# A change to a kernel

A Trainium2 kernel in raw Bass. Each change is traced through the code before it is run; then its result is given, and at the end why.

## The inputs

From the reference program:

~~~python
kernel_name = 'mk_metaformer_d4_conv_nchw256_r4_1cf09a'
~~~

The reference program's inputs, by name, type and shape:

~~~text
x: float32 [16, 64, 16, 16]
L0_conv_conv_up_w: float32 [32, 64, 3, 3]
L0_conv_conv_up_b: float32 [32]
L0_conv_centroids: float32 [32, 64]
L0_conv_upfc_w: float32 [64, 2048]
L0_conv_upfc_b: float32 [64]
L0_conv_t1_w: float32 [64, 128, 1, 1]
L0_conv_t1_b: float32 [64]
L0_conv_t2_w: float32 [64, 64, 1, 1]
L0_conv_t2_b: float32 [64]
L0_ffn_attention_mask: float32 [8, 1, 1, 1024]
L0_ffn_wr: float32 [64, 1]
L0_ffn_br: float32 [1]
L0_ffn_w1: float32 [64, 256]
L0_ffn_b1: float32 [256]
L0_ffn_w2: float32 [256, 64]
L0_ffn_b2: float32 [64]
L1_conv_w1: float32 [32, 64]
L1_conv_w2: float32 [64, 32]
L1_conv_w_enc: float32 [1, 64]
L1_conv_b_enc: float32 [1]
L1_ffn_gate_w: float32 [64, 16]
L1_ffn_gate_b: float32 [16]
L1_ffn_w1: float32 [16, 64, 128]
L1_ffn_w2: float32 [16, 64, 128]
L1_ffn_w3: float32 [16, 128, 64]
L2_conv_wq: float32 [128, 64]
L2_conv_wdw: float32 [64, 1, 3, 3]
L2_conv_wpw: float32 [256, 64]
L2_conv_wout: float32 [64, 128]
L2_conv_bout: float32 [64]
L2_ffn_Wr: float32 [64, 8]
L2_ffn_br: float32 [8]
L2_ffn_ln_g: float32 [8, 64]
L2_ffn_ln_b: float32 [8, 64]
L2_ffn_W1: float32 [8, 64, 256]
L2_ffn_b1: float32 [8, 256]
L2_ffn_W2: float32 [8, 256, 64]
L2_ffn_b2: float32 [8, 64]
L3_conv_w: float32 [64, 64, 3, 3]
L3_ffn_Wr: float32 [64, 8]
L3_ffn_br: float32 [8]
L3_ffn_W1: float32 [8, 64, 128]
L3_ffn_b1: float32 [8, 128]
L3_ffn_W2: float32 [8, 128, 64]
L3_ffn_b2: float32 [8, 64]
L3_ffn_gamma: float32 [64]
L3_ffn_beta: float32 [64]
~~~

## The kernel

This version passes the check below. Parts that the changes do not touch are left out, as marked.

~~~python
from contextlib import ExitStack, contextmanager
import concourse.bass as bass
from concourse import mybir
F32 = mybir.dt.float32
F32R = mybir.dt.float32r
I32 = mybir.dt.int32
ALU = mybir.AluOpType
ACT = mybir.ActivationFunctionType
X_AXIS = mybir.AxisListType.X
P = 128
B, C, H, W = 16, 64, 16, 16
PIX = H * W
TOK = B * PIX
NT = TOK // P
G = 4
TG = NT // G
# ... lines 17 to 24 left out
TOPK0 = PIX // 2 - 1
# ... lines 26 to 30 left out
def build(nc, a, out):
    ctx = ExitStack()
    with ctx:
# ... lines 34 to 75 left out
        ps = ctx.enter_context(nc.psum_tensor("ps", [P, 8, 512], F32))
# ... lines 77 to 81 left out
        X = sb("X", [P, NT, C])
        XIN = sb("XIN", [P, B // 2, PIX])
# ... lines 84 to 106 left out
        convT = [sb(f"convT{i}", [P, 2, PIX], region="early") for i in range(2)]
# ... lines 108 to 138 left out
        mlp_hid = [sb(f"mlp_hid{i}", [P, 2, PIX], region="early") for i in range(2)]
        mlp_out = [sb(f"mlp_out{i}", [P, 2, PIX], region="early") for i in range(2)]
        wr0 = sb("wr0", [P, 1], region="early")
        wr_slide = sb("wr_slide", [P, 2 * B - 2], region="early")
        br0 = sb("br0", [P, 1])
# ... lines 144 to 147 left out
        wl = sb("wl", [B, PIX], region="early")
        wm = sb("wm", [P, NT])
        tk = sb("tk", [B, PIX + 1], region="early")
# ... lines 151 to 241 left out
        conv_copy = [sb(f"conv_copy{i}", [P, 2, PIX], region="last") for i in range(2)]
# ... lines 243 to 267 left out
        gelu_buf = [hid_buf[i // 2][:, (i % 2) * PIX:(i % 2 + 1) * PIX] for i in range(8)]
        sum_copy = [sb(f"sum_copy{i}", [P, PIX], region="last") for i in range(2)]
# ... lines 270 to 290 left out
        vlink, plink = vchain.link, pchain.link
# ... lines 292 to 334 left out
        s_cu, s_t, s_fc = [[sem(f"w_{part}_{step}") for step in ("ps", "copied")] for part in ("cu", "t", "fc")]
        def keep_clock(pe, bank, count, tile=None):
            tile = ones if tile is None else tile
            for _ in range(count):
                pe.matmul(ps[:, bank, 0:P], tile[:, :], tile[:, :], start=True, stop=True)
        def xt_tensor(pe):
            pe.wait_ge(s["ident"], 1)
            keep_clock(pe, 2, 5, ident)
# ... lines 343 to 352 left out
        def w0_tensor(pe):
# ... lines 354 to 363 left out
            keep_clock(pe, 2, 6, ident)
# ... lines 365 to 421 left out
        def ln_norm(act, g, rstd_sem, u_sem, src=X, dst=None, by_dve=TG // 2):
            act.wait_ge(*rstd_sem(g + 1))
            for t in range(by_dve, TG):
                tt = g * TG + t
                last = act.activation(U[:, tt, :] if dst is None else dst[:, t, :], src[:, tt, :], ACT.Identity,
                                      bias=nmr[:, tt:tt + 1], scale=rstd[:, tt:tt + 1])
            last.then_inc(u_sem.sem, 1)
# ... lines 429 to 463 left out
        def ln_norm_vector(dve, g, rstd_sem, u_sem, src=X, dst=None, by_dve=TG // 2):
            if by_dve:
                dve.wait_ge(*rstd_sem(g + 1))
            for t in range(by_dve):
# ... lines 468 to 470 left out
            if by_dve:
# ... lines 472 to 484 left out
        def to_padded(act, bank, xp, qi, done, extra_wait=None):
# ... lines 486 to 490 left out
        sig1 = signals((G, "c0_v c0_var c0_scale c0_xc c0_fs c0_xs c0_lt c0_sub c0_le c0_sa c0_up"),
                       (G, "c0_ft_ps c0_ft c0_xt_ps c0_xp c0_cv_ps c0_cv"),
                       (1, "u_block u_sq u_n2 u_sqrt u_inv u_bc u_share u_tot u_tsq u_upn u_fc u_upv u_v u_vd"),
                       (G, "t_h_ps t_h t_o_ps t_o t_b_ps x1"))
# ... lines 495 to 561 left out
        def c0_scalar(act):
# ... lines 563 to 571 left out
            def conv_out(g):
# ... lines 573 to 575 left out
                for r in range(2):
                    last = act.activation(convT[g % 2][:, r, :], ps[:, 2 + r, 0:PIX], ACT.Identity, bias=b_cu[:, :])
# ... lines 578 to 595 left out
        def c0_tensor(pe):
# ... lines 597 to 606 left out
            def conv(g):
# ... lines 608 to 611 left out
                for step in range(5):
                    for part in range(2):
                        t = 5 * part + step
                        if t == 9:
                            continue
                        dy, dx = t // 3, t % 3
                        for q in range(2):
                            for r in range(2):
                                cols = slice((2 * q + part) * K0, (2 * q + part + 1) * K0)
                                last = pe.matmul(ps[cols, 2 + r, 0:PIX], w_cu_t[half(r), t, :],
                                                 xp[half(r), q, dy:dy + H, dx:dx + W], start=(step == 0), stop=(t in (4, 8)))
                last.then_inc(m["c0_cv_ps"].sem, 1)
            def logits_t(g):
# ... lines 625 to 628 left out
                keep_clock(pe, 6, 2, ident)
# ... lines 630 to 653 left out
            for g in range(G + 1):
# ... lines 655 to 658 left out
                if g == G:
                    keep_clock(pe, 1, 8)
                if g >= 1:
                    pool_up(g - 1)
                    if g == G - 1:
                        keep_clock(pe, 1, 3)
# ... lines 665 to 714 left out
        def u_tensor(pe):
            pe.wait_ge(*m["c0_cv"](G))
            fc_tensor(pe)
            keep_clock(pe, 1, 4)
# ... lines 719 to 724 left out
            keep_clock(pe, 1, 3)
# ... lines 726 to 737 left out
            keep_clock(pe, 1, 4)
# ... lines 739 to 748 left out
        def t_tensor(pe):
            def hidden(g):
                if g >= 2:
                    pe.wait_ge(*m["t_h"](g - 1))
                for r in range(2):
                    for q in range(2):
                        last = pe.matmul(ps[half(q), T_HID[g % 2][r], 0:PIX], t1a_t[half(r), :],
                                         tokP[half(r), (2 * g + q) * PIX:(2 * g + q + 1) * PIX], start=True, stop=True)
                last.then_inc(m["t_h_ps"].sem, 1)
            def outp(g):
# ... lines 759 to 761 left out
                for q in range(2):
                    for r in range(2):
                        last = pe.matmul(ps[half(r), 4 + q, 0:PIX], t2_t[half(q), :], mlp_hid[g % 2][half(q), r, :], start=True, stop=True)
                last.then_inc(m["t_o_ps"].sem, 1)
            def back(g):
                pe.wait_ge(*m["t_o"](g + 1))
                if g >= 2:
                    pe.wait_ge(*m["x1"](g - 1))
# ... lines 770 to 773 left out
                last.then_inc(m["t_b_ps"].sem, 1)
# ... lines 775 to 783 left out
        def t_scalar(act):
            act.wait_ge(*m["u_vd"](1))
            wwait(act, "b_t2")
            def first(g):
# ... lines 788 to 790 left out
                for r in range(2):
                    last = act.activation(mlp_hid[g % 2][:, r, :], ps[:, T_HID[g % 2][r], 0:PIX], ACT.Relu, bias=V[:, g, r:r + 1])
                last.then_inc(m["t_h"].sem, 1)
            def second(g):
                act.wait_ge(*m["t_o_ps"](g + 1))
                if g >= 2:
                    act.wait_ge(*m["t_b_ps"](g - 1))
                for q in range(2):
                    last = act.activation(mlp_out[g % 2][:, q, :], ps[:, 4 + q, 0:PIX], ACT.Relu, bias=b_t2[:, :])
                last.then_inc(m["t_o"].sem, 1)
            first(0)
            first(1)
            for g in range(G):
                second(g)
                if g + 2 < G:
                    first(g + 2)
        def t_vector(dve):
            for g in range(G):
                xs = X[:, g * TG:(g + 1) * TG, :]
                dve.wait_ge(*m["t_b_ps"](g + 1))
                dve.tensor_tensor(xs, xs, ps[:, g % 2, :].rearrange("p (t c) -> p t c", c=C), ALU.add).then_inc(m["x1"].sem, 1)
                ln_stats_of(dve, g, m["x1"], m["f_var"])
        sig2 = signals((G, "f_var f_rstd f_xd f_xu f_u f_yb x2 f_y_ps f_y f_yt_ps f_ft_ps f_ft"),
                       (1, "f_tk_ps f_mask f_mt_ps f_wm"), (2 * NCHUNK, "f_h_ps f_h"))
        m.update(sig2)
        def f_sync(sp):
            for h in range(2):
                wdma(sp, "wr0", wr0[h * C:(h + 1) * C, :], a["L0_ffn_wr"])
            wdma(sp, "wr0", br0[:, :], a["L0_ffn_br"].unsqueeze(0).to_broadcast([P, 1]))
            for h in range(2):
                wdma(sp, "f1", f1_raw[h * C:(h + 1) * C, :], a["L0_ffn_w1"])
            wdma(sp, "f2", b_f1[:, :], a["L0_ffn_b1"].rearrange("(h p) -> p h", p=P))
            wdma(sp, "f2", f2[:, :, :], a["L0_ffn_w2"].rearrange("(h p) o -> p h o", p=P))
            for h in range(2):
                wdma(sp, "b_f2", b_f2[h * C:(h + 1) * C, :], a["L0_ffn_b2"].unsqueeze(1))
        def ln_pool(pool, eps, var_sem, rstd_sem):
            for g in range(G):
                ln_rstd(pool, g, eps, var_sem, rstd_sem)
        def ln_vector(dve, rstd_sem, u_sem, fs_sem, ps_sem, extra=None, by_dve=TG // 2):
            for g in range(G):
                sl = slice(g * TG, (g + 1) * TG)
                ln_norm_vector(dve, g, rstd_sem, u_sem, by_dve=by_dve)
                if g >= 2:
                    dve.wait_ge(*ps_sem(2 * (g - 1)))
                split(dve, tok_split[g % 2], U[:, sl, :], fs_sem)
                if extra:
                    extra(g, sl)
        def ln_tensor(pe, fs_sem, ps_sem, ft_sem, first_wait=(), then=None, fill=None):
            for g in range(G):
                pe.wait_ge(*fs_sem(g + 1))
                if g >= 1:
                    pe.wait_ge(*ft_sem(2 * g))
                else:
                    for sem_, v in first_wait:
                        pe.wait_ge(*sem_(v))
                transpose_tiles(pe, tok_split[g % 2], (0, 1), ps_sem)
                if fill:
                    fill(pe, g)
                if g >= 1 and then:
                    then(g - 1)
            if then:
                pe.wait_ge(*ft_sem(2 * G))
                then(G - 1)
        def ln_scalar(act, rstd_sem, u_sem, ps_sem, ft_sem, first_wait=(), sums=None, by_dve=TG // 2):
            ln_norm(act, 0, rstd_sem, u_sem, by_dve=by_dve)
            for g in range(G):
                if g + 1 < G:
                    ln_norm(act, g + 1, rstd_sem, u_sem, by_dve=by_dve)
                if g == 0:
                    for sem_, v in first_wait:
                        act.wait_ge(*sem_(v))
                for j in (2 * g, 2 * g + 1):
                    act.wait_ge(*ps_sem(j + 1))
                    if sums is None:
                        act.activation(tokT[:, j * CHUNK:(j + 1) * CHUNK], ps[:, j % 2, :], ACT.Copy).then_inc(ft_sem.sem, 1)
                        continue
                    for r in range(2):
                        src, dst = [x.rearrange("p (h r s) -> p r h s", h=2, r=2)[:, r, :, :]
                                    for x in (ps[:, j % 2, :], tokT[:, j * CHUNK:(j + 1) * CHUNK])]
                        last = act.activation(dst, src, ACT.Copy, accum_out=sums[:, 2 * j + r:2 * j + r + 1])
# ... lines 871 to 893 stand in the diff
            dve.scalar_tensor_tensor(tk[:, 0:PIX], tk[:, 0:PIX], -2.9e38, wl[:, :], ALU.is_le, ALU.mult).then_inc(m["f_mask"].sem, 1)
            v_consts(dve)
            dve.wait_ge(*m["f_mt_ps"](1))
            dve.tensor_copy(wm[:, :].rearrange("p (q h r) -> p q h r", h=2, r=2),
                            ps[:, 7, 0:2 * B].rearrange("p (h q r) -> p q h r", h=2, r=2)).then_inc(m["f_wm"].sem, 1)
            dve.wait_ge(*m["f_wm"](1))
            for g in range(G):
                sl = slice(g * TG, (g + 1) * TG)
                dve.wait_ge(*m["f_yt_ps"](g + 1))
                dve.wait_ge(*m["f_u"](g + 1))
                dve.tensor_tensor(Y[:, sl, :], ps[:, YB[g], :].rearrange("p (t c) -> p t c", c=C), bc(wm[:, sl], C),
                                  ALU.mult).then_inc(m["f_yb"].sem, 1)
                dve.wait_ge(*m["f_yb"](g + 1))
                dve.tensor_tensor(X[:, sl, :], X[:, sl, :], Y[:, sl, :], ALU.add).then_inc(m["x2"].sem, 1)
                ln_stats_of(dve, g, m["x2"], m["v_var"])
            ln_norm_vector(dve, G - 1, m["v_rstd"], m["v_u"])
            dve.sem_inc(m["v_last"].sem, 1)
        def f_weights(dve):
            wwait(dve, "wr0")
            vlink(dve.memset(wr_slide[:, :], 0.0))
            for r in range(2):
                rows = slice(r * C, (r + 1) * C)
                last = dve.tensor_copy(wr_slide[rows, B - 2 + r:B - 1 + r], wr0[rows, :])
            last.then_inc(s_wr, 1)
        s_wr = sem("wr_placed")
        def f_scalar(act):
# ... lines 920 to 930 stand in the diff
            def gelu(u):
                for r in range(2):
                    act.wait_ge(*m["f_h_ps"](2 * u + r + 1))
                    if u >= 4:
                        act.wait_ge(*m["f_y_ps"](u // 2 - 1))
                    act.activation(ffn_hid[u % 4][:, r, :], ps[:, HID0[u % 2] + r, :], ACT.Gelu_apprx_tanh,
                                   bias=b_f1[:, u % 2:u % 2 + 1]).then_inc(m["f_h"].sem, 1)
            def move(g):
                act.wait_ge(*m["f_y_ps"](g + 1))
                if g >= 2:
                    act.wait_ge(*m["f_yt_ps"](g - 1))
                act.activation(ffn_outT[g % 2][:, :], ps[:, 4, :], ACT.Identity, bias=b_f2[:, :]).then_inc(m["f_y"].sem, 1)
            for g in range(G + 1):
                if g < G:
                    gelu(2 * g)
                    gelu(2 * g + 1)
                if g >= 1:
                    move(g - 1)
                if g < G:
                    e1_weights_scalar(act, 2 * g)
                    e1_weights_scalar(act, 2 * g + 1)
        HID0 = (2, 0)
        def f_tensor(pe):
            def pairs(g):
# ... lines 955 to 962 stand in the diff
                    keep_clock(pe, g % 2, 2)
                pe.wait_ge(*m["f_xu"](g + 1))
                pe.wait_ge(*m["f_xd"](g + 1))
                for i in range(4):
                    last = pe.transpose(ps[:, g % 2, i * P:(i + 1) * P], pair(U, g * TG + 2 * i), ident[:, :])
                last.then_inc(m["f_ft_ps"].sem, 1)
            def logits(g):
                if g == 0:
                    pe.wait_ge(s_wr, 1)
                pe.wait_ge(*m["f_ft"](g + 1))
                for q in (2 * g, 2 * g + 1):
                    last = pe.matmul(ps[0:B, 7, 0:PIX], wr_slide[:, B - 2 - 2 * q:2 * B - 2 - 2 * q], tokP[:, q * PIX:(q + 1) * PIX],
                                     start=(q == 0), stop=(q == B // 2 - 1))
                if g == G - 1:
                    last.then_inc(m["f_tk_ps"].sem, 1)
            for g in range(G):
                pairs(g)
                if g >= 1:
                    logits(g - 1)
            logits(G - 1)
            wwait(pe, "f2")
            wwait(pe, "f1")
            pe.wait_ge(*m["t_o"](G))
            def hidden(u):
                g, hc = u // 2, u % 2
                for r in range(2):
                    if u >= 2:
                        pe.wait_ge(*m["f_h"](2 * (u - 2) + r + 1))
                    pe.matmul(ps[:, HID0[u % 2] + r, :], f1_raw[half(r), hc * P:(hc + 1) * P],
                              tokP[half(r), g * CHUNK:(g + 1) * CHUNK], start=True, stop=True).then_inc(m["f_h_ps"].sem, 1)
            def outp(g):
                pe.wait_ge(*m["f_h"](4 * g + 4))
                if g >= 1:
                    pe.wait_ge(*m["f_y"](g))
                for hc in range(2):
                    for r in range(2):
                        last = pe.matmul(ps[half(r), 4, :], f2[:, hc, :], ffn_hid[(2 * g + hc) % 4][:, r, :],
                                         start=(hc == 0), stop=(hc == 1))
                last.then_inc(m["f_y_ps"].sem, 1)
            def back(g):
                pe.wait_ge(*m["f_y"](g + 1))
                if g >= 2:
                    pe.wait_ge(*m["f_yb"](g - 1))
                for i in range(4):
                    last = pe.transpose(ps[:, YB[g], i * P:(i + 1) * P], ffn_outT[g % 2][:, i * P:(i + 1) * P], ident[:, :])
                last.then_inc(m["f_yt_ps"].sem, 1)
            hidden(0)
            hidden(1)
            for g in range(G + 1):
                if g + 1 < G:
                    hidden(2 * g + 2)
                    hidden(2 * g + 3)
                if g == G - 1:
                    pe.wait_ge(*m["f_mask"](1))
                    for h in range(2):
                        last = pe.transpose(ps[:, 7, h * B:(h + 1) * B], tk[:, h * P:(h + 1) * P], ident[0:B, 0:B])
                    last.then_inc(m["f_mt_ps"].sem, 1)
                if g < G:
                    outp(g)
                if g >= 1:
                    back(g - 1)
        retire(sig1)
        sig3 = signals((G, "v_var v_rstd v_u v_sb_ps x3"), (2, "v_bits v_band"),
                       (1, "v_last v_ori_ps v_ori v_lg_ps v_a v_y v_h_ps v_h v_s_ps v_s v_w_ps v_w"))
        m.update(sig3)
        def v_sync(sp):
            wdma(sp, "wenc", wenc[:, :], a["L1_conv_w_enc"].rearrange("o c -> c o"))
            wdma(sp, "wenc", b_enc[:, :], a["L1_conv_b_enc"].unsqueeze(0).to_broadcast([C, 1]))
            wdma(sp, "l1w", l1w1_raw[:, :], a["L1_conv_w1"])
            wdma(sp, "l1w", l1w2_raw[:, :], a["L1_conv_w2"])
        def v_iota(pool):
            pool.iota(pidx[:, :], pattern=[[0, 1]], base=0, channel_multiplier=1).then_inc(m["v_bits"].sem, 1)
            pool.iota(rev[:, :], pattern=[[-1, 16]], base=16, channel_multiplier=0,
                      allow_small_or_imprecise_dtypes=True).then_inc(m["v_bits"].sem, 1)
        def v_pool(pool):
            ln_pool(pool, 1e-6, m["v_var"], m["v_rstd"])
        def v_consts(dve):
            dve.wait_ge(*m["v_bits"](2))
            dve.tensor_scalar(pbit[0][:, :], pidx[:, :], 1, None, ALU.bitwise_and)
            vlink(dve.tensor_scalar(pbit[1][:, :], pidx[:, :], 4, None, ALU.logical_shift_right))
            vlink(dve.tensor_scalar(pbit[2][:, :], pbit[1][:, :], 1, None, ALU.bitwise_and))
            scale = 0.5 / (PIX // 4)
# ... lines 1045 to 1088 left out
        def v_scalar(act):
            for g in range(G):
                ln_norm(act, g, m["v_rstd"], m["v_u"], by_dve=TG // 2 if g == G - 1 else 0)
# ... lines 1092 to 1098 left out
        def v_tensor(pe):
# ... lines 1100 to 1104 left out
            for b in range(B):
# ... lines 1106 to 1108 left out
                if b % BG == 0:
                    keep_clock(pe, 3, 6)
# ... lines 1111 to 1118 left out
            keep_clock(pe, 3, 6)
# ... lines 1120 to 1123 left out
            keep_clock(pe, 3, 4)
# ... lines 1125 to 1149 left out
        def router_logits(dve, mm, rts, half, ne, bias, bank, rescale=None):
# ... lines 1151 to 1218 left out
        def add_weighed(pool, mm, pairs, between):
            pool.sem_inc(mm["acc"].sem, 1)
# ... lines 1221 to 1371 left out
        def e1_front(dve, g):
            ln_norm_vector(dve, g, e1["rstd"], e1["xu"], by_dve=E1_BY_DVE[g])
# ... lines 1374 to 1376 left out
        def e1_vector(dve):
# ... lines 1378 to 1380 left out
            dve.sem_inc(mm["m1"].sem, 2)
            dve.sem_inc(mm["w"].sem, 2)
            dve.sem_inc(mm["ta"].sem, 1)
# ... lines 1384 to 1428 left out
        def e1_scalar(act):
            mm = e1
            for g in range(G + 1):
                if g < G:
                    ln_norm(act, g, mm["rstd"], mm["xu"], by_dve=E1_BY_DVE[g])
# ... lines 1434 to 1437 left out
            act.sem_inc(mm["act"].sem, 2)
# ... lines 1439 to 1457 left out
        def e1_tensor(pe):
# ... lines 1459 to 1466 left out
            def fill(pe, g):
                keep_clock(pe, 3, 8 if g == 0 else 3)
            pe.wait_ge(*m["x3"](2))
            keep_clock(pe, 3, 18)
# ... lines 1471 to 1481 left out
            pe.sem_inc(mm["o_ps"].sem, 4)
            pe.sem_inc(mm["t_ps"].sem, 1)
# ... lines 1484 to 1630 left out
        def d_scalar(act):
# ... lines 1632 to 1653 left out
            def kexp(j):
# ... lines 1655 to 1659 left out
                for r in range(2):
                    b = 2 * j + r
                    last = act.activation(k_exp[j % 2][:, r * PIX:(r + 1) * PIX], ps[:, 5, r * PIX:(r + 1) * PIX], ACT.Exp,
# ... lines 1663 to 1684 left out
            for j in range(NCHUNK):
# ... lines 1686 to 1689 left out
                if j % 2 == 1 and j >= 5:
                    ln_norm(act, j // 2 - 2, e2["rstd"], e2["xu"])
        def d_tensor(pe):
# ... lines 1693 to 1743 left out
            def qtr(g):
                if g == G - 1:
                    keep_clock(pe, 0, 8)
# ... lines 1747 to 1751 left out
            keep_clock(pe, 0, 14)
# ... lines 1753 to 1796 left out
            for j in range(NCHUNK):
                if j + 1 < NCHUNK:
                    att(j + 1)
                if j == 0:
                    keep_clock(pe, 0, 3)
# ... lines 1802 to 1876 left out
        def e2_vector(dve):
            mm = e2
            dve.sem_inc(mm["w"].sem, 2)
            dve.sem_inc(mm["ta"].sem, 1)
# ... lines 1881 to 1895 left out
            def chunk(i, prev):
                for p in range(PAIRS2):
# ... lines 1898 to 1904 left out
                    if prev is None:
                        continue
# ... lines 1907 to 1917 left out
        def e2_scalar(act):
            mm = e2
            for g in range(G):
# ... lines 1921 to 1923 left out
                if g + 2 < G:
                    ln_norm(act, g + 2, mm["rstd"], mm["xu"])
            act.wait_ge(*prep["bias"](1))
            act.sem_inc(mm["act"].sem, 4)
# ... lines 1928 to 1941 left out
        def e2_tensor(pe):
            mm = e2
            def fill(pe, g):
                bias_tensor(pe, g)
                if g:
                    keep_clock(pe, 2, 3)
# ... lines 1948 to 1956 left out
            pe.sem_inc(mm["o_ps"].sem, 2)
            pe.sem_inc(mm["t_ps"].sem, 1)
# ... lines 1959 to 1967 left out
            def chunk(i, prev):
                for p in range(PAIRS2):
                    if p == 1 and prev is None:
                        keep_clock(pe, 5, 10)
# ... lines 1972 to 2003 left out
        def q_scalar(act):
# ... lines 2005 to 2011 left out
            def move(g):
# ... lines 2013 to 2015 left out
                for r in range(2):
                    last = act.activation(conv_copy[g % 2][:, r, :], ps[:, 2 + 2 * (g % 2) + r, 0:PIX], ACT.Copy)
                last.then_inc(m["q_cv"].sem, 1)
            act.wait_ge(*m["q_edge"](2))
            padded(0)
            for g in range(G):
                if g + 1 < G:
                    padded(g + 1)
                move(g)
                if g == 0:
                    chunk_norm(act, NCHUNK - 1, m["q_rstd"], m["q_u"])
        def q_tensor(pe):
            pe.wait_ge(*m["q_w"](1))
            def tr(g):
                pe.wait_ge(*m["q_u"](2 * g + 2))
                if g >= 2:
                    pe.wait_ge(*m["q_xp"](g - 1))
                elif g == 0:
                    pe.wait_ge(*e2["act"](4 + NCHUNK * U2))
                for i in range(4):
                    t = g * TG + 2 * i
                    last = pe.transpose(ps[:, g % 2, i * P:(i + 1) * P], U[:, t:t + 2, :].rearrange("p t c -> p (t c)"), ident[:, :])
                last.then_inc(m["q_ft_ps"].sem, 1)
            def conv(g):
                xp = padded_pair[g % 2][:, :, :].rearrange("p q (y x) -> p q y x", x=PADW)
                pe.wait_ge(*m["q_xp"](g + 1))
                if g >= 2:
                    pe.wait_ge(*m["q_cv"](g - 1))
                elif g == 1:
                    pe.wait_ge(*e2["w"](2 + NCHUNK * PAIRS2))
                for t in range(9):
                    dy, dx = t // 3, t % 3
                    for r in range(2):
                        for q in range(2):
                            rows, cols = slice(r * C, (r + 1) * C), slice(q * C, (q + 1) * C)
                            last = pe.matmul(ps[cols, 2 + 2 * (g % 2) + r, 0:PIX], cw_t[rows, t, :],
                                             xp[rows, q, dy:dy + H, dx:dx + W], start=(t == 0), stop=(t == 8))
                last.then_inc(m["q_cv_ps"].sem, 1)
            def back(g):
                pe.wait_ge(*m["q_cv"](g + 1))
                if g >= 2:
                    pe.wait_ge(*m["x7"](g - 1))
                elif g == 1:
                    pe.wait_ge(*e2["ta"](1 + NCHUNK))
                for r in range(2):
                    for h in range(2):
                        dst = ps[:, 6 + g % 2, :].rearrange("p (q h r c) -> p h r q c", q=2, h=2, r=2)[:, h, r, :, :]
                        last = pe.matmul(dst, conv_copy[g % 2][:, r, h * P:(h + 1) * P], ident[:, :], is_transpose=True)
                last.then_inc(m["q_t_ps"].sem, 1)
            tr(0)
            tr(1)
            experts_back(pe, e2, PAIRS2, NCHUNK - 1)
            conv(0)
            for g in range(1, G):
                if g == 1:
                    tr(2)
                conv(g)
                back(g - 1)
                if g == 1:
                    tr(3)
            back(G - 1)
        retire(e2)
        NU = 2 * B
        sig8 = signals((G, "i_var i_rstd i_fs i_u i_xb z_var z_rstd z_u x8 i_ft_ps i_ft"),
                       (1, "i_sum i_mean i_lg_ps i_l i_e i_rw i_ld_ps i_l2 i_e2 i_w i_we i_top i_tr_ps i_tr i_bc_ps i_ready"),
                       (4 + NU, "i_h"), (8 + NU, "i_y_ps"), (NU, "i_h_ps i_ws i_ws2"), (2 + NCHUNK, "i_yc i_t_ps i_z"))
        m.update(sig8)
        CAP = -(-TOK * 5 // 4 // E3)
        def i_sync(sp):
            sp.wait_ge(*m["x5"](G))
            for h in range(2):
                wdma(sp, "i8", wr_8[h * C:(h + 1) * C, :], a["L3_ffn_Wr"])
            wdma(sp, "i8", br_8[:, :], a["L3_ffn_br"].unsqueeze(0).to_broadcast([B, E3]))
            wdma(sp, "i8", gam[:, :], a["L3_ffn_gamma"].unsqueeze(0).to_broadcast([P, C]))
            wdma(sp, "i8", bet[:, :], a["L3_ffn_beta"].unsqueeze(0).to_broadcast([P, C]))
            for h in range(2):
                wdma(sp, "i8", w1_8raw[h * C:(h + 1) * C, :, :], a["L3_ffn_W1"].rearrange("e d f -> d e f"))
            wdma(sp, "i8", w2_8[:, :, :], a["L3_ffn_W2"].rearrange("e f o -> f e o"))
            wdma(sp, "i8", b1_8[:, :], a["L3_ffn_b1"])
            wdma(sp, "i8", b2_8[:, :], a["L3_ffn_b2"])
# ... lines 2096 to 2105 stand in the diff
                ids = pool.value_load(packed[0:1, i // 2:i // 2 + 1], min_val=0, max_val=E3 ** 8 - 1)
                for n in range(4 * (i % 2), 4 * (i % 2) + 4):
                    e = pool.snap((ids >> (3 * n)) & (E3 - 1), min_val=0, max_val=E3 - 1)
                    pool.wait_ge(*m["i_y_ps"](4 * i + 4))
                    u = 4 * i + n % 4
                    pool.tensor_tensor(w2_pick[n][:, :], w2_8[:, bass.ds(e, 1), :].rearrange("p e c -> p (e c)"),
                                       wsel[:, u:u + 1].to_broadcast([P, C]), ALU.mult).then_inc(m["i_ws2"].sem, 1)
            for i in range(NCHUNK):
                picks(i)
                if i in (4, 6):
                    ln_rstd(pool, (i - 4) // 2, 1e-5, m["z_var"], m["z_rstd"])
            for g in (2, 3):
                ln_rstd(pool, g, 1e-5, m["z_var"], m["z_rstd"])
        Z_BY_DVE = (0, 0, TG // 2, TG // 2)
        I_BY_DVE = (0, 0, TG // 2, TG // 2)
        HB, SUM, BACK = (2, 3, 4, 5), (6, 1), (7, 0)
        def i_vector(dve):
            wwait(dve, "i8")
            vlink(dve.memset(mean8[:, :], 0.0))
            for g in range(G):
                dve.wait_ge(*m["i_rstd"](g + 1))
                if not I_BY_DVE[g]:
                    dve.sem_inc(m["i_fs"].sem, 1)
                    continue
                for t in range(I_BY_DVE[g]):
                    tt = g * TG + t
                    last = dve.tensor_scalar(U[:, tt, :], X[:, tt, :], rstd[:, tt:tt + 1], nmr[:, tt:tt + 1], ALU.mult, ALU.add)
                last.then_inc(m["i_fs"].sem, 1)
            dve.wait_ge(*m["i_sum"](1))
            for r in range(2):
                last = dve.tensor_scalar(mean8[half(r), :].rearrange("p (q r) -> p r q", r=2)[:, r, :], ps[half(r), 3, C:C + B // 2],
                                         1.0 / PIX, None, ALU.mult)
            last.then_inc(m["i_mean"].sem, 1)
            dve.wait_ge(*m["i_lg_ps"](1))
            vlink(dve.tensor_tensor(im[0][:, :], ps[0:B, 3, 0:E3], br_8[:, :], ALU.add))
            vlink(dve.tensor_reduce(i1[0][:, :], im[0][:, :], X_AXIS, ALU.max))
            dve.tensor_scalar(im[1][:, :], im[0][:, :], i1[0][:, :], None, ALU.subtract).then_inc(m["i_l"].sem, 1)
            dve.wait_ge(*m["i_e"](1))
            vlink(dve.tensor_reduce(i1[0][:, :], im[2][:, :], X_AXIS, ALU.add))
            vlink(dve.reciprocal(i1[1][:, :], i1[0][:, :]))
            dve.tensor_scalar(im[3][:, :], im[2][:, :], i1[1][:, :], None, ALU.mult).then_inc(m["i_rw"].sem, 1)
            dve.wait_ge(*m["i_ld_ps"](1))
            vlink(dve.tensor_scalar(im[4][:, :], ps[0:B, 3, 0:E3], float(PIX), None, ALU.mult))
            vlink(dve.reciprocal(im[5][:, :], im[4][:, :]))
            vlink(dve.tensor_scalar(im[4][:, :], im[5][:, :], float(CAP), 1.0, ALU.mult, ALU.min))
            vlink(dve.tensor_tensor(im[0][:, :], im[3][:, :], im[4][:, :], ALU.mult))
            vlink(dve.tensor_reduce(i1[0][:, :], im[0][:, :], X_AXIS, ALU.max))
            dve.tensor_scalar(im[1][:, :], im[0][:, :], i1[0][:, :], None, ALU.subtract).then_inc(m["i_l2"].sem, 1)
            dve.wait_ge(*m["i_e2"](1))
            vlink(dve.tensor_reduce(i1[0][:, :], im[2][:, :], X_AXIS, ALU.add))
            vlink(dve.reciprocal(i1[1][:, :], i1[0][:, :]))
            vlink(dve.tensor_scalar(im[3][:, :], im[2][:, :], i1[1][:, :], None, ALU.mult))
            rv = rev[0:B, 0:E3]
            for k in range(2):
                prob = im[3] if k == 0 else im[6]
                vlink(dve.tensor_reduce(i1[2 + k][:, :], prob[:, :], X_AXIS, ALU.max))
                vlink(dve.tensor_scalar(im[4][:, :], prob[:, :], i1[2 + k][:, :], None, ALU.is_equal))
                vlink(dve.tensor_tensor(im[5][:, :], im[4][:, :], rv, ALU.mult))
                vlink(dve.tensor_reduce(i1[1][:, :], im[5][:, :], X_AXIS, ALU.max))
                dve.tensor_scalar(iw[:, k, 0:1], i1[1][:, :], -1.0, 16.0, ALU.mult, ALU.add)
                vlink(dve.tensor_scalar(hot[:, k, :], im[5][:, :], i1[1][:, :], None, ALU.is_equal))
                if k == 0:
                    vlink(dve.scalar_tensor_tensor(im[6][:, :], hot[:, 0, :], -2.0, im[3][:, :], ALU.mult, ALU.add))
            dve.tensor_tensor(i1[0][:, :], i1[3][:, :], i1[2][:, :], ALU.subtract).then_inc(m["i_w"].sem, 1)
            dve.wait_ge(*m["i_we"](1))
            vlink(dve.tensor_scalar(i1[3][:, :], i1[1][:, :], 1.0, None, ALU.add))
            vlink(dve.reciprocal(iw[:, 0, 1:2], i1[3][:, :]))
            vlink(dve.tensor_tensor(iw[:, 1, 1:2], i1[1][:, :], iw[:, 0, 1:2], ALU.mult))
            vlink(dve.tensor_scalar(im[0][:, :], hot[:, 0, :], iw[:, 0, 1:2], None, ALU.mult))
            dve.scalar_tensor_tensor(im[7][:, :], hot[:, 1, :], iw[:, 1, 1:2], im[0][:, :], ALU.mult, ALU.add)
            dve.tensor_tensor(dia[:, :, :, :].rearrange("p b k v -> p b (k v)"), bc(ident[0:B, 0:B], 4),
                              bcm(iw[:, :, :].rearrange("p k v -> p (k v)"), B), ALU.mult).then_inc(m["i_top"].sem, 1)
            dve.wait_ge(*m["i_tr_ps"](1))
            tp = ps[0:E3, 2, :]
            dve.tensor_copy(hotT[:, :, :].rearrange("p k b -> p (k b)"), tp[:, 0:2 * B])
            dve.tensor_copy(dwT[:, :], tp[:, 2 * B:3 * B])
            pairs = ps[:, 2, P:P + 4 * B].rearrange("p (n v) -> p n v", v=2)
            vlink(dve.tensor_tensor(placed[:, :].rearrange("p (a n) -> p a n", n=8), pairs[:, :, 0].rearrange("p (a n) -> p a n", n=8),
                                    bcm(pow8[:, :], 4), ALU.mult))
            vlink(dve.tensor_reduce(packed_f[:, :], placed[:, :].rearrange("p (a n) -> p a n", n=8), X_AXIS, ALU.add))
# ... lines 2186 to 2191 left out
            dve.sem_inc(m["i_z"].sem, 2)
# ... lines 2193 to 2209 left out
            def zout(g):
                sl = slice(g * TG, (g + 1) * TG)
                xc = tok_tmp[g % 2][:, :, :]
                ln_norm_vector(dve, g, m["z_rstd"], m["z_u"], src=U, dst=tok_tmp[g % 2], by_dve=Z_BY_DVE[g])
# ... lines 2214 to 2226 left out
        def i_scalar(act):
# ... lines 2228 to 2230 left out
            ln_norm(act, 0, m["i_rstd"], m["i_u"], by_dve=I_BY_DVE[0])
            for g in range(G):
                if g + 1 < G:
                    ln_norm(act, g + 1, m["i_rstd"], m["i_u"], by_dve=I_BY_DVE[g + 1])
# ... lines 2235 to 2242 left out
            act.sem_inc(m["i_yc"].sem, 2)
            act.sem_inc(m["i_h"].sem, 4)
            def gelu(i):
                for n in range(4):
# ... lines 2247 to 2249 left out
                    act.activation(gelu_buf[4 * (i % 2) + n], ps[:, HB[n], 0:PIX], ACT.Gelu,
                                   bias=b1u[:, k, b:b + 1]).then_inc(m["i_h"].sem, 1)
            def move(i):
                act.wait_ge(*m["i_y_ps"](4 * i + 12))
                act.wait_ge(*m["i_t_ps"](i + 1))
                act.activation(sum_copy[i % 2][:, :], ps[:, SUM[i % 2], 0:PIX], ACT.Identity,
# ... lines 2256 to 2271 left out
            for g in (2, 3):
                act.wait_ge(*m["x8"](g - 1))
                ln_norm(act, g, m["z_rstd"], m["z_u"], src=U, dst=tok_tmp[g % 2], by_dve=Z_BY_DVE[g])
        def i_tensor(pe):
            for g in range(G):
                keep_clock(pe, 4, 3)
                pe.wait_ge(*m["i_u"](g + 1))
                if I_BY_DVE[g]:
                    pe.wait_ge(*m["i_fs"](g + 1))
# ... lines 2281 to 2291 left out
            keep_clock(pe, 4, 3)
# ... lines 2293 to 2297 left out
            keep_clock(pe, 4, 20)
# ... lines 2299 to 2310 left out
            keep_clock(pe, 4, 4)
            pe.wait_ge(*m["i_ready"](1))
            pe.wait_ge(*m["i_ft"](G))
            pe.sem_inc(m["i_y_ps"].sem, 8)
            pe.sem_inc(m["i_t_ps"].sem, 2)
            def hidden(i):
                for n in range(4):
# ... lines 2318 to 2320 left out
                    pe.matmul(ps[:, HB[n], 0:PIX], w1_pick[i % 2][half(r), k, :], tokP[half(r), i * PIX:(i + 1) * PIX],
                              start=True, stop=True).then_inc(m["i_h_ps"].sem, 1)
            def outp(i):
# ... lines 2324 to 2326 left out
                for k in range(2):
                    for r in range(2):
                        first = 4 * (i % 2)
                        pe.matmul(ps[half(r), SUM[i % 2], 0:PIX], w2_pick[first + 2 * r + k][:, :], gelu_buf[first + 2 * k + r], start=(k == 0),
# ... lines 2331 to 2451 left out
~~~

## The check

Each version is built for the chip and then run in the instruction-level simulator with its race detector on. The run must end, and the outputs must be finite and agree with the reference within bounds. A version can fail by a data race, a semaphore race, a deadlock, NaN or inf, wrong values, a read of memory that it has not written, or a refusal by the build. The simulator fills memory that was never written with NaN and refuses most reads of bytes that still belong to an earlier tile. The race detector takes semaphore waits and drains, with what follows from them, as order. Queue order serves between TensorE's matmuls and transposes, except in the row-tile case below; on another engine it does not order a compute instruction's write after an earlier compute instruction's read, whatever the distance. It also counts as data races, when nothing orders them, two engines on one PSUM bank and 32-partition quadrant, reads included; two matmuls from different row tiles of one tiling mode into one bank and quadrant; and two Pool instructions in which different Q7 cores both read or both write the same 16 partitions, the cores being counted from each operand's start partition. A wait on an engine's compute instruction covers its earlier compute instructions. Most reads of SBUF or PSUM bytes last written under another tensor's name are refused, padding included.

## Change 1, to the kernel above

~~~diff
--- before.py
+++ after.py
@@ -871,23 +871,27 @@
                     last.then_inc(ft_sem.sem, 1)
         def f_pool(pool):
             ln_pool(pool, 1e-5, m["f_var"], m["f_rstd"])
+            pool.wait_ge(*m["f_xu"](G))
+            pool.wait_ge(*m["f_xd"](G))
             for g in range(G):
                 sl = slice(g * TG, (g + 1) * TG)
-                pool.wait_ge(*m["f_xu"](g + 1))
-                pool.wait_ge(*m["f_xd"](g + 1))
                 pool.tensor_tensor(X[:, sl, :], X[:, sl, :], U[:, sl, :], ALU.add).then_inc(m["f_u"].sem, 1)
         YB = (6, 5, 6, 5)
+        F_BY_DVE = (0, 0, TG // 2, TG // 2)
         def f_vector(dve):
             for g in range(G):
                 dve.wait_ge(*m["f_rstd"](g + 1))
-                for t in range(TG // 2):
+                if not F_BY_DVE[g]:
+                    dve.sem_inc(m["f_xd"].sem, 1)
+                    continue
+                for t in range(F_BY_DVE[g]):
                     tt = g * TG + t
                     last = dve.tensor_scalar(U[:, tt, :], X[:, tt, :], rstd[:, tt:tt + 1], nmr[:, tt:tt + 1], ALU.mult, ALU.add)
                 last.then_inc(m["f_xd"].sem, 1)
             dve.memset(tk[:, PIX:PIX + 1], 3.0e38)
             dve.wait_ge(*m["f_tk_ps"](1))
+            dve.tensor_scalar(tk[:, 0:PIX], ps[0:B, 7, 0:PIX], br0[0:B, :], None, ALU.add)
             vlink(dve.tensor_scalar(wl[:, :], ps[0:B, 7, 0:PIX], br0[0:B, :], None, ALU.add))
-            vlink(dve.tensor_copy(tk[:, 0:PIX], wl[:, :]))
             for i in range((TOPK0 + 1) // 8):
                 vlink(dve.max(m8[:, :], tk[:, :]))
                 vlink(dve.match_replace(tk[:, :], m8[:, :], tk[:, :], -3.0e38))
@@ -920,11 +924,11 @@
             def pairs(g):
                 act.wait_ge(*m["f_ft_ps"](g + 1))
                 act.activation(tokP[:, g * CHUNK:(g + 1) * CHUNK], ps[:, g % 2, :], ACT.Copy).then_inc(m["f_ft"].sem, 1)
-            ln_norm(act, 0, m["f_rstd"], m["f_xu"])
+            ln_norm(act, 0, m["f_rstd"], m["f_xu"], by_dve=F_BY_DVE[0])
             act.wait_ge(*m["t_h_ps"](G))
             for g in range(G):
                 if g + 1 < G:
-                    ln_norm(act, g + 1, m["f_rstd"], m["f_xu"])
+                    ln_norm(act, g + 1, m["f_rstd"], m["f_xu"], by_dve=F_BY_DVE[g + 1])
                 pairs(g)
             wwait(act, "f2")
             wwait(act, "b_f2")
@@ -955,8 +959,8 @@
                 if g >= 2:
                     pe.wait_ge(*m["f_ft"](g - 1))
                 elif g == 0:
-                    pe.wait_ge(*m["x1"](G - 1))
-                    keep_clock(pe, 0, 11)
+                    pe.wait_ge(*m["x1"](G - 2))
+                    keep_clock(pe, 7, 11)
                     pe.wait_ge(*m["x1"](G))
                     pe.wait_ge(*m["t_h"](G))
                 if g >= 1:
@@ -2096,10 +2100,10 @@
         def i_pool(pool):
             ln_pool(pool, 1e-5, m["i_var"], m["i_rstd"])
             wwait(pool, "i8")
+            pool.wait_ge(*m["i_fs"](G))
+            pool.wait_ge(*m["i_u"](G))
             for g in range(G):
                 sl = slice(g * TG, (g + 1) * TG)
-                pool.wait_ge(*m["i_fs"](g + 1))
-                pool.wait_ge(*m["i_u"](g + 1))
                 pool.tensor_tensor(X[:, sl, :], X[:, sl, :], bcm(bet[:, :], TG), ALU.add).then_inc(m["i_xb"].sem, 1)
             pool.wait_ge(*m["i_tr"](1))
             def picks(i):
~~~

### Trace

1. The hunks, in the diff's order.
- `f_pool`: the waits on `f_xu` and `f_xd` move ahead of the loop and ask for G=4. The adds on X and U stay.
- `F_BY_DVE = (0, 0, 4, 4)`, since TOK=4096, NT=32 and TG=8. In `f_vector`, groups 0 and 1 give only `dve.sem_inc` on `f_xd`; groups 2 and 3 still write four tiles of U.
- Top-k front: `tk[:, 0:PIX]` is now written from PSUM bank 7 without a link, then `wl` is written with `vlink`. The copy from `wl` is gone.
- `f_scalar`: `ln_norm` takes `by_dve=F_BY_DVE[...]`, so ACT writes all eight U tiles for groups 0 and 1.
- `f_tensor` `pairs(0)`: the wait becomes `x1(2)` instead of `x1(3)`, and the eleven dummy matmuls go to bank 7 instead of bank 0.
- `i_pool`: the waits on `i_fs` and `i_u` move ahead of the loop with G.

2. U coverage. ACT runs `for t in range(by_dve, TG)`.
- g=0: ACT writes tiles 0..7, DVE none.
- g=1: ACT writes 8..15.
- g=2: DVE writes 16..19, ACT 20..23.
- g=3: DVE writes 24..27, ACT 28..31.

All 32 tiles are written once, and `last` is bound in every executed loop because `continue` precedes the empty ones. PE `pairs(g)` waits `f_xu(g+1)` and `f_xd(g+1)`, so the transposes read complete groups.

3. Does `f_xd` count correctly? DVE passes `f_rstd(1)` and adds 1, passes `f_rstd(2)` and adds 1, then the tile instructions of g=2 and g=3 take it to 3 and 4. The Trainium skill's PSUM page warns that an increment on a sequencer instruction does not signal completion of earlier engine work. Here groups 0 and 1 have no DVE U write to announce; their data is announced by `f_xu`. Both sequencer increments are issued before the first engine increment, whose instructions are issued later, so value 3 always comes from g=2 and value 4 from g=3. All increments come from one engine. No wait can be met by a different increment.

4. Is the wider ACT write to U safe against older accesses of tiles 0..3 and 8..11? ACT waits `f_rstd(g+1)`. That comes from Pool's `ln_rstd`, which follows `f_var` from DVE, given by `ln_stats_of(dve, g, m["x1"], m["f_var"])`. DVE had waited `t_b_ps(g+1)` from PE, and PE `back(g)` had waited `t_o(g+1)` from ACT. A wait on an engine's compute instruction covers its earlier compute instructions, so old DVE, Pool, PE and ACT uses from the stages before t are all behind. The same chain covers ACT's read of the `x1` result, and the `f_rstd` wait covers `rstd` and `nmr`.

5. Pool's in-place add on X. ACT now reads X tiles 0..3 and 8..15's first half too. Pool waits `f_xu(4)` and `f_xd(4)` before any add, so every normalization read of X and every write of U is complete. This is stricter than per-group waits.

6. Can the stricter waits deadlock?
- `f_xd(4)` needs DVE to pass `f_rstd(1..4)`, which Pool gives in `ln_pool` before its new waits.
- `f_xu(4)` needs ACT to run `ln_norm(3)` at loop g=2, after `pairs(0)` and `pairs(1)`. Those need `f_ft_ps(1)` and `f_ft_ps(2)`, for which PE needs `x1(4)`, `t_h(4)`, `f_xu(1..2)` and `f_xd(1..2)`.
- None needs `f_u`. DVE first waits `f_u(1)` in the last loop, after the masks, by which time its `f_xd` increments are issued.

There is no cycle.

7. Later writers. The v stage rewrites `rstd`, `nmr` and U. DVE's `x2` follows `f_u`, which follows Pool's waits for all ACT and DVE normalization; then come `v_var`, Pool and `v_rstd`. ACT's rewrite of its own earlier tiles is ordered through that loop, and Pool's reads of U are covered by `f_u`.

8. The top-k front. Trip order is: memset of `tk[:, 256:257]`, wait `f_tk_ps(1)`, unlinked write of `tk[:, 0:256]`, linked write of `wl`, then `max` reading `tk[:, :]`. Could `max` see a stale `tk`? The vector page of the Trainium skill warns that the DRAIN does not make a same-engine read-after-write safe. The link on `wl` makes DVE wait on the later instruction, and that wait covers the earlier `tk` write and the memset. `vlink`'s body is left out, but the chain of `max` and `match_replace` through `m8` and `tk` rests on it being a completion wait. The memset and the new write touch disjoint columns.

9. Are the operands of the new `tk` write legal and ready? One tensor input is in PSUM, `ps[0:B, 7, 0:PIX]`, with scalar `br0[0:B, :]` and an fp32 SBUF output. It is the same form as the `wl` line. `br0` arrives on the `wr0` transfers that `f_weights` awaits on DVE. Values equal the former copy. Old DVE uses of `tk`'s bytes up to `f_xd(4)` are behind `f_tk_ps(1)`, through PE `pairs(3)`, ACT's `f_ft(4)` and `logits(3)`. The last scalar_tensor_tensor still compares `tk` with -2.9e38 and multiplies by `wl`, both linked.

10. Bank 7 for the dummy matmuls. Could another engine still be in it? The t stage uses banks 0/1 for `back`, 4/5 for `outp`, and `T_HID` for `hidden`; the value of `T_HID` is left out and may contain 7. In the worst case ACT's `first(3)` reads bank 7, and the `t_h(4)` wait now comes after `keep_clock(pe, 7, 11)`. However, ACT's order is second(0), first(2), second(1), first(3), second(2), second(3). PE `back(3)` does `pe.wait_ge(*m["t_o"](g + 1))`, that is `t_o(4)`, given by second(3), which covers first(3). `back(3)` must run for `t_b_ps(4)`, and it belongs to the t stage ahead of `f_tensor` on PE (the call order is not printed). So ACT is out of bank 7.

11. DVE during the dummies. After `x1(2)`, DVE may still read banks 0 and 1 for groups 2 and 3 in `ps[:, g % 2, :]`. With the old bank 0 the wait `x1(3)` was needed; with bank 7 neither read collides. The real writes to bank 0 in `pairs(0)` still stand behind `x1(4)`. Any u-stage DVE use is behind `u_vd`, which ACT awaits before `t_h`.

12. Residue in bank 7. The dummies write [128, 0:128] with start and stop. `logits(0)` starts with q=0 and `start=True`, which by the Trainium skill's PSUM page clears the written bits of the bank for its quadrant and overwrites columns 0..255 of rows 0..15. The remaining seven matmuls accumulate on that. Dummy and logits matmuls both use all 128 rows, so no differing row tiles meet. DVE reads bank 7 after `f_tk_ps`, and PE touches it again only after `f_mask`; meanwhile it uses banks 0..6.

13. `i_pool`. `i_fs(4)` comes from the printed first loop of `i_vector`, which waits only `i_rstd`, supplied by Pool's `ln_pool` beforehand. `i_u(4)` comes from ACT's `ln_norm(3)` at loop g=2. ACT lines 2235 to 2242 and PE lines 2281 to 2291 are left out, but no printed line before that point waits `i_xb`, and Pool offers nothing else between. The later Pool work waits `i_tr(1)`, reached through PE and DVE without a printed need for `i_xb`. All X reads by the normalizations precede the adds, so the order is only stricter.

14. Weighing. No certain fault appears. The riskiest new access is the write of bank 7 before `t_h(4)`; it closes on `pe.wait_ge(*m["t_o"](g + 1))` in `back(3)`. The second is the unlinked `tk` write, closed by the link on `wl`. What remains open is the unprinted lines around `i_xb` and the PE call order. The version is expected to pass.

Verdict before the run: it passes the check (chance of passing: 90 in 100).

### Result

The version passed the check. It also gave the right result on a Trainium2 chip.

## Why change 1 passed

A near version failed with a data race:

~~~text
PsumBankConflict: PSUM bank conflict (core 0): DVE READ(ps) and the earlier PE WRITE(ps) both use PSUM bank 0, partitions 0-31, and nothing orders them: the earlier instruction is PE instruction #396 and engine DVE is only synchronized with PE instructions through #381.
Prior Instruction I-5913 :  PE Matmult out=[dt.float32@ps_set:[[4096, 128], [1, 128]]] in=[dt.float32@ones_50_set:[[128, 128], [1, 128]], dt.float32@ones_50_set:[[128, 128], [1, 128]]] start_tensor_calc=True stop_tensor_calc=True tile_size=(128, 128) tile_position=(0, 0) 
[cut]
~~~

From that version to this one:

~~~diff
--- before.py
+++ after.py
@@ -961,5 +961,5 @@
                 elif g == 0:
                     pe.wait_ge(*m["x1"](G - 2))
-                    keep_clock(pe, 0, 11)
+                    keep_clock(pe, 7, 11)
                     pe.wait_ge(*m["x1"](G))
                     pe.wait_ge(*m["t_h"](G))
~~~

The weakest place is the fill in `pairs(0)`: the wait before it is only `x1(G - 2)`, that is `x1(2)`. At that value the adds in `t_vector` for g=2 and g=3 may still be running, and they read `ps[:, g % 2, :]`, banks 0 and 1.

`keep_clock(pe, 7, 11)` touches neither bank. The first f-stage writes to banks 0 and 1 stand behind `pe.wait_ge(*m["x1"](G))`. Bank 7 is free by then of ACT's PSUM reads in `first`, whatever `T_HID` holds, because `back(3)` waits `t_o(4)`, which ACT gives after `first(3)`.

The near version differs only in the bank, `keep_clock(pe, 0, 11)`, and the message names a PE write of [128, 128] to bank 0 with a DVE read of bank 0. The DVE read is likely the g=2 add, since 2 % 2 = 0; the message does not name the line. In the starting kernel `x1(G - 1)` protected bank 0, because x1(3) means the g=2 add has finished.

The rule comes from the message and the Trainium skill's PSUM page alike: two engines on one bank and quadrant must be ordered, reads included. The page calls this a real collision on the chip; the near version on a chip is not run.

The trace in hindsight. The forecast was right. Step 11 decided it: with `x1(2)` passed, DVE may still read banks 0 and 1, and bank 7 avoids both; the near version's bank 0 conflict confirms that. Step 10 closed the ACT side through `t_o(4)`. Step 8 rested on the unprinted body of `vlink`, step 10 on the unprinted call order on PE, and step 13 on left-out lines about `i_xb`. The pass settles these for the simulator run, and the separate chip run gave the right result.

To carry over. When a wait before dummy matmuls is loosened by a group, list which PSUM banks other engines may still read at the new count, and check that the dummy bank is none of them.
